# Last layer's head on the PE stream: dense2 split into halves and rescheduled around dense3 and inverse_x

A Trainium2 kernel in raw Bass, reviewed for correctness before it was run.

## The reference

~~~python
import numpy as np
import jax
import jax.numpy as jnp
def _softmax(x, axis=-1):
    return jax.nn.softmax(x, axis=axis)
def _gelu(x):
    return jax.nn.gelu(x, approximate=True)
def _silu(x):
    return jax.nn.silu(x)
def _sigmoid(x):
    return jax.nn.sigmoid(x)
def _layernorm(x, axis=-1, eps=1e-05):
    m = jnp.mean(x, axis=axis, keepdims=True)
    v = jnp.var(x, axis=axis, keepdims=True)
    return (x - m) / jnp.sqrt(v + eps)
def _scatter_add(tgt, idx, src, axis=0):
    return tgt.at[idx].add(src)
def _segment_sum(src, seg, n):
    return jax.ops.segment_sum(src, seg, n)
kernel_name = 'mk_vit_tower_cls_d1_tok_img256_r4_c111fc'
def setup_inputs(seed: int=0):
    np.random.seed(seed)
    _w = jnp.asarray
    def _rec_inputs():
        import jax
        import jax.numpy as jnp
        _rk = jax.random.key(seed)
        x = -0.000596345 + 1.00056 * jax.random.normal(jax.random.fold_in(_rk, 1), (128, 64, 64, 3), jnp.float32)
        cls_tok = 0.02 * jax.random.normal(jax.random.fold_in(_rk, 5), (1, 1, 64), jnp.float32)
        return (x, cls_tok)
    x, cls_tok = _rec_inputs()
    def _L0_tok_setup():
        import jax, jax.numpy as jnp
        import numpy as np
        B, H, W = (16, 64, 64)
        WIDTH, LAYERS, M1, M2 = (32, 4, 12, 12)
        EPS = 1e-05
        def layer_norm(x, g, b):
            mu = jnp.mean(x, axis=-1, keepdims=True)
            var = jnp.mean((x - mu) ** 2, axis=-1, keepdims=True)
            return (x - mu) * jax.lax.rsqrt(var + EPS) * g + b
        def gelu(x):
            return jax.nn.gelu(x, approximate=False)
        def spectral_conv(x, w1, w2):
            b, c, h, w = x.shape
            x_ft = jnp.fft.rfft2(x)
            out_ft = jnp.zeros((b, w1.shape[1], h, w // 2 + 1), dtype=x_ft.dtype)
            out_ft = out_ft.at[:, :, :M1, :M2].set(jnp.einsum('bixy,ioxy->boxy', x_ft[:, :, :M1, :M2], w1))
            out_ft = out_ft.at[:, :, -M1:, :M2].set(jnp.einsum('bixy,ioxy->boxy', x_ft[:, :, -M1:, :M2], w2))
            return jnp.fft.irfft2(out_ft, s=(h, w))
        key = jax.random.key(seed)
        ks = jax.random.split(key, 16)
        scale = 1.0 / (WIDTH * WIDTH)
        d = {'x': jax.random.normal(ks[0], (B, H, W, 3), jnp.float32), 'fc0_w': jax.random.normal(ks[1], (3, WIDTH), jnp.float32) * 0.5, 'fc0_b': jnp.zeros((WIDTH,), jnp.float32), 'ln0_g': jnp.ones((WIDTH,), jnp.float32), 'ln0_b': jnp.zeros((WIDTH,), jnp.float32), 'w1r': jax.random.uniform(ks[2], (LAYERS, WIDTH, WIDTH, M1, M2), jnp.float32) * scale, 'w1i': jax.random.uniform(ks[3], (LAYERS, WIDTH, WIDTH, M1, M2), jnp.float32) * scale, 'w2r': jax.random.uniform(ks[4], (LAYERS, WIDTH, WIDTH, M1, M2), jnp.float32) * scale, 'w2i': jax.random.uniform(ks[5], (LAYERS, WIDTH, WIDTH, M1, M2), jnp.float32) * scale, 'conv_w': jax.random.normal(ks[6], (LAYERS, WIDTH, WIDTH), jnp.float32) * (1.0 / np.sqrt(WIDTH)), 'conv_b': jnp.zeros((LAYERS, WIDTH), jnp.float32), 'ln_g': jnp.ones((LAYERS, WIDTH), jnp.float32), 'ln_b': jnp.zeros((LAYERS, WIDTH), jnp.float32), 'fc1_w': jax.random.normal(ks[7], (WIDTH, 128), jnp.float32) * (1.0 / np.sqrt(WIDTH)), 'fc1_b': jnp.zeros((128,), jnp.float32), 'fc2_w': jax.random.normal(ks[8], (128, 64), jnp.float32) * (1.0 / np.sqrt(128)), 'fc2_b': jnp.zeros((64,), jnp.float32), 'fc3_w': jax.random.normal(ks[9], (64, 1), jnp.float32) * (1.0 / np.sqrt(64)), 'fc3_b': jnp.zeros((1,), jnp.float32)}
        return d
    _L0_tok_all = _L0_tok_setup()
    _L0_tok_in = {k: v for k, v in _L0_tok_all.items() if k in ('fc0_w', 'fc0_b', 'ln0_g', 'ln0_b', 'w1r', 'w1i', 'w2r', 'w2i', 'conv_w', 'conv_b', 'ln_g', 'ln_b', 'fc1_w', 'fc1_b', 'fc2_w', 'fc2_b', 'fc3_w', 'fc3_b')}
    del _L0_tok_all
    def _L0_attn_setup():
        import jax, jax.numpy as jnp
        import numpy as np
        B, L, D, N, R = (8, 512, 64, 16, 16)
        key = jax.random.key(seed)
        ks = jax.random.split(key, 6)
        s = 0.02
        x = jax.random.normal(ks[0], (B, L, D), jnp.float32)
        W_xproj = jax.random.normal(ks[1], (R + 3 * N, D), jnp.float32) * s
        W_xbproj = jax.random.normal(ks[2], (R, D), jnp.float32) * s
        W_dt = jax.random.normal(ks[3], (D, R), jnp.float32) * s
        b_dt = jax.random.normal(ks[4], (D,), jnp.float32) * s
        A_log = jnp.log(jnp.broadcast_to(jnp.arange(1, N + 1, dtype=jnp.float32), (D, N)))
        D_skip = jnp.ones((D,), jnp.float32)
        W_out = jax.random.normal(ks[5], (D, D), jnp.float32) * s
        return dict(x=x, W_xproj=W_xproj, W_xbproj=W_xbproj, W_dt=W_dt, b_dt=b_dt, A_log=A_log, D_skip=D_skip, W_out=W_out)
    _L0_attn_all = _L0_attn_setup()
    _L0_attn_in = {k: v for k, v in _L0_attn_all.items() if k in ('W_xproj', 'W_xbproj', 'W_dt', 'b_dt', 'A_log', 'D_skip', 'W_out')}
    del _L0_attn_all
    def _L0_ffn_setup():
        import jax, jax.numpy as jnp
        import numpy as np
        B, T, C = (64, 96, 64)
        NH, NKV = (4, 2)
        HD = C // NH
        NREP = NH // NKV
        NE, TOPK = (8, 2)
        HID = int(8 / 3 * C)
        EPS_RMS = 1e-06
        def _rope_tables(t_len):
            inv_freq = 1.0 / 10000.0 ** (np.arange(0, HD, 2, dtype=np.float32) / HD)
            t = np.arange(t_len, dtype=np.float32)
            freqs = np.outer(t, inv_freq)
            emb = np.concatenate([freqs, freqs], axis=-1)
            return (jnp.asarray(np.cos(emb)), jnp.asarray(np.sin(emb)))
        def _rotate_half(x):
            h = x.shape[-1] // 2
            return jnp.concatenate([-x[..., h:], x[..., :h]], axis=-1)
        def _rmsnorm(v, w):
            return v * jax.lax.rsqrt(jnp.mean(v * v, axis=-1, keepdims=True) + EPS_RMS) * w
        key = jax.random.key(seed)
        ks = jax.random.split(key, 10)
        s = lambda k, shape: jax.random.normal(k, shape, jnp.float32) * 0.02
        return {'x': jax.random.normal(ks[0], (B, T, C), jnp.float32), 'ln1_w': jnp.ones((C,), jnp.float32), 'ln2_w': jnp.ones((C,), jnp.float32), 'wq': s(ks[1], (NH * HD, C)), 'wk': s(ks[2], (NKV * HD, C)), 'wv': s(ks[3], (NKV * HD, C)), 'wo': s(ks[4], (C, C)), 'router_w': s(ks[5], (NE, C)), 'w1': s(ks[6], (NE, HID, C)), 'w2': s(ks[7], (NE, C, HID)), 'w3': s(ks[8], (NE, HID, C))}
    _L0_ffn_all = _L0_ffn_setup()
    _L0_ffn_in = {k: v for k, v in _L0_ffn_all.items() if k in ('ln1_w', 'ln2_w', 'wq', 'wk', 'wv', 'wo', 'router_w', 'w1', 'w2', 'w3')}
    del _L0_ffn_all
    return {'x': x, 'cls_tok': cls_tok, 'L0_tok_fc0_w': _L0_tok_in['fc0_w'], 'L0_tok_fc0_b': _L0_tok_in['fc0_b'], 'L0_tok_ln0_g': _L0_tok_in['ln0_g'], 'L0_tok_ln0_b': _L0_tok_in['ln0_b'], 'L0_tok_w1r': _L0_tok_in['w1r'], 'L0_tok_w1i': _L0_tok_in['w1i'], 'L0_tok_w2r': _L0_tok_in['w2r'], 'L0_tok_w2i': _L0_tok_in['w2i'], 'L0_tok_conv_w': _L0_tok_in['conv_w'], 'L0_tok_conv_b': _L0_tok_in['conv_b'], 'L0_tok_ln_g': _L0_tok_in['ln_g'], 'L0_tok_ln_b': _L0_tok_in['ln_b'], 'L0_tok_fc1_w': _L0_tok_in['fc1_w'], 'L0_tok_fc1_b': _L0_tok_in['fc1_b'], 'L0_tok_fc2_w': _L0_tok_in['fc2_w'], 'L0_tok_fc2_b': _L0_tok_in['fc2_b'], 'L0_tok_fc3_w': _L0_tok_in['fc3_w'], 'L0_tok_fc3_b': _L0_tok_in['fc3_b'], 'L0_attn_W_xproj': _L0_attn_in['W_xproj'], 'L0_attn_W_xbproj': _L0_attn_in['W_xbproj'], 'L0_attn_W_dt': _L0_attn_in['W_dt'], 'L0_attn_b_dt': _L0_attn_in['b_dt'], 'L0_attn_A_log': _L0_attn_in['A_log'], 'L0_attn_D_skip': _L0_attn_in['D_skip'], 'L0_attn_W_out': _L0_attn_in['W_out'], 'L0_ffn_ln1_w': _L0_ffn_in['ln1_w'], 'L0_ffn_ln2_w': _L0_ffn_in['ln2_w'], 'L0_ffn_wq': _L0_ffn_in['wq'], 'L0_ffn_wk': _L0_ffn_in['wk'], 'L0_ffn_wv': _L0_ffn_in['wv'], 'L0_ffn_wo': _L0_ffn_in['wo'], 'L0_ffn_router_w': _L0_ffn_in['router_w'], 'L0_ffn_w1': _L0_ffn_in['w1'], 'L0_ffn_w2': _L0_ffn_in['w2'], 'L0_ffn_w3': _L0_ffn_in['w3']}
def reference(x, cls_tok, L0_tok_fc0_w, L0_tok_fc0_b, L0_tok_ln0_g, L0_tok_ln0_b, L0_tok_w1r, L0_tok_w1i, L0_tok_w2r, L0_tok_w2i, L0_tok_conv_w, L0_tok_conv_b, L0_tok_ln_g, L0_tok_ln_b, L0_tok_fc1_w, L0_tok_fc1_b, L0_tok_fc2_w, L0_tok_fc2_b, L0_tok_fc3_w, L0_tok_fc3_b, L0_attn_W_xproj, L0_attn_W_xbproj, L0_attn_W_dt, L0_attn_b_dt, L0_attn_A_log, L0_attn_D_skip, L0_attn_W_out, L0_ffn_ln1_w, L0_ffn_ln2_w, L0_ffn_wq, L0_ffn_wk, L0_ffn_wv, L0_ffn_wo, L0_ffn_router_w, L0_ffn_w1, L0_ffn_w2, L0_ffn_w3):
    import jax
    import jax.numpy as jnp
    def _L0_tok_ref(x, fc0_w, fc0_b, ln0_g, ln0_b, w1r, w1i, w2r, w2i, conv_w, conv_b, ln_g, ln_b, fc1_w, fc1_b, fc2_w, fc2_b, fc3_w, fc3_b):
        import jax, jax.numpy as jnp
        import numpy as np
        B, H, W = (16, 64, 64)
        WIDTH, LAYERS, M1, M2 = (32, 4, 12, 12)
        EPS = 1e-05
        def layer_norm(x, g, b):
            mu = jnp.mean(x, axis=-1, keepdims=True)
            var = jnp.mean((x - mu) ** 2, axis=-1, keepdims=True)
            return (x - mu) * jax.lax.rsqrt(var + EPS) * g + b
        def gelu(x):
            return jax.nn.gelu(x, approximate=False)
        def spectral_conv(x, w1, w2):
            b, c, h, w = x.shape
            x_ft = jnp.fft.rfft2(x)
            out_ft = jnp.zeros((b, w1.shape[1], h, w // 2 + 1), dtype=x_ft.dtype)
            out_ft = out_ft.at[:, :, :M1, :M2].set(jnp.einsum('bixy,ioxy->boxy', x_ft[:, :, :M1, :M2], w1))
            out_ft = out_ft.at[:, :, -M1:, :M2].set(jnp.einsum('bixy,ioxy->boxy', x_ft[:, :, -M1:, :M2], w2))
            return jnp.fft.irfft2(out_ft, s=(h, w))
        h = layer_norm(x @ fc0_w + fc0_b, ln0_g, ln0_b)
        h = jnp.transpose(h, (0, 3, 1, 2))
        for i in range(LAYERS):
            w1 = w1r[i] + 1j * w1i[i]
            w2 = w2r[i] + 1j * w2i[i]
            x1 = spectral_conv(h, w1, w2)
            x2 = jnp.einsum('bchw,oc->bohw', h, conv_w[i]) + conv_b[i][None, :, None, None]
            h = x1 + x2
            h = jnp.transpose(h, (0, 2, 3, 1))
            h = layer_norm(h, ln_g[i], ln_b[i])
            if i < LAYERS - 1:
                h = gelu(h)
            h = jnp.transpose(h, (0, 3, 1, 2))
        h = jnp.transpose(h, (0, 2, 3, 1))
        h = gelu(h @ fc1_w + fc1_b)
        h = gelu(h @ fc2_w + fc2_b)
        h = h @ fc3_w + fc3_b
        return h[..., 0]
    def _L0_attn_ref(x, W_xproj, W_xbproj, W_dt, b_dt, A_log, D_skip, W_out):
        import jax, jax.numpy as jnp
        import numpy as np
        B, L, D, N, R = (8, 512, 64, 16, 16)
        A = -jnp.exp(A_log)
        xf = jnp.flip(x, axis=1)
        x_dbl = x @ W_xproj.T
        delta_r, Bf, Bb, C = jnp.split(x_dbl, [R, R + N, R + 2 * N], axis=-1)
        delta = jax.nn.softplus(delta_r @ W_dt.T + b_dt)
        delta_b = jax.nn.softplus(xf @ W_xbproj.T @ W_dt.T + b_dt)
        deltaA = jnp.exp(delta[..., None] * A)
        dBu = delta[..., None] * Bf[..., None, :] * x[..., None] + delta_b[..., None] * Bb[..., None, :] * xf[..., None]
        def step(h, inp):
            dA, du, c = inp
            h = dA * h + du
            return (h, jnp.einsum('bdn,bn->bd', h, c))
        h0 = jnp.zeros((x.shape[0], D, N), x.dtype)
        _, ys = jax.lax.scan(step, h0, (jnp.swapaxes(deltaA, 0, 1), jnp.swapaxes(dBu, 0, 1), jnp.swapaxes(C, 0, 1)))
        y = jnp.swapaxes(ys, 0, 1)
        y = y + x * D_skip + xf * D_skip
        return y @ W_out.T
    def _L0_ffn_ref(x, ln1_w, ln2_w, wq, wk, wv, wo, router_w, w1, w2, w3):
        import jax, jax.numpy as jnp
        import numpy as np
        B, T, C = (64, 96, 64)
        NH, NKV = (4, 2)
        HD = C // NH
        NREP = NH // NKV
        NE, TOPK = (8, 2)
        HID = int(8 / 3 * C)
        EPS_RMS = 1e-06
        def _rope_tables(t_len):
            inv_freq = 1.0 / 10000.0 ** (np.arange(0, HD, 2, dtype=np.float32) / HD)
            t = np.arange(t_len, dtype=np.float32)
            freqs = np.outer(t, inv_freq)
            emb = np.concatenate([freqs, freqs], axis=-1)
            return (jnp.asarray(np.cos(emb)), jnp.asarray(np.sin(emb)))
        def _rotate_half(x):
            h = x.shape[-1] // 2
            return jnp.concatenate([-x[..., h:], x[..., :h]], axis=-1)
        def _rmsnorm(v, w):
            return v * jax.lax.rsqrt(jnp.mean(v * v, axis=-1, keepdims=True) + EPS_RMS) * w
        Bx, Tx, Cx = x.shape
        h = _rmsnorm(x, ln1_w)
        q = (h @ wq.T).reshape(Bx, Tx, NH, HD).transpose(0, 2, 1, 3)
        k = (h @ wk.T).reshape(Bx, Tx, NKV, HD).transpose(0, 2, 1, 3)
        v = (h @ wv.T).reshape(Bx, Tx, NKV, HD).transpose(0, 2, 1, 3)
        cos, sin = _rope_tables(Tx)
        cos, sin = (cos[None, None], sin[None, None])
        q = q * cos + _rotate_half(q) * sin
        k = k * cos + _rotate_half(k) * sin
        k = jnp.repeat(k, NREP, axis=1)
        v = jnp.repeat(v, NREP, axis=1)
        scores = jnp.einsum('bhtd,bhsd->bhts', q, k) / jnp.sqrt(jnp.float32(HD))
        causal = jnp.tril(jnp.ones((Tx, Tx), dtype=bool))
        scores = jnp.where(causal[None, None], scores, jnp.float32(-1e+30))
        att = jax.nn.softmax(scores, axis=-1)
        y = jnp.einsum('bhts,bhsd->bhtd', att, v).transpose(0, 2, 1, 3).reshape(Bx, Tx, Cx)
        x = x + y @ wo.T
        flat = _rmsnorm(x, ln2_w).reshape(-1, Cx)
        probs = jax.nn.softmax(flat @ router_w.T, axis=-1)
        tp, ti = jax.lax.top_k(probs, TOPK)
        tp = tp / (jnp.sum(tp, axis=-1, keepdims=True) + 1e-09)
        weights = jnp.sum(tp[..., None] * jax.nn.one_hot(ti, NE, dtype=flat.dtype), axis=1)
        out = jnp.zeros_like(flat)
        for e in range(NE):
            hh = jax.nn.silu(flat @ w1[e].T) * (flat @ w3[e].T)
            out = out + weights[:, e:e + 1] * (hh @ w2[e].T)
        return x + out.reshape(Bx, Tx, Cx)
    h = _L0_tok_ref(x, L0_tok_fc0_w, L0_tok_fc0_b, L0_tok_ln0_g, L0_tok_ln0_b, L0_tok_w1r, L0_tok_w1i, L0_tok_w2r, L0_tok_w2i, L0_tok_conv_w, L0_tok_conv_b, L0_tok_ln_g, L0_tok_ln_b, L0_tok_fc1_w, L0_tok_fc1_b, L0_tok_fc2_w, L0_tok_fc2_b, L0_tok_fc3_w, L0_tok_fc3_b)
    h = jnp.concatenate([jnp.broadcast_to(cls_tok, (h.shape[0], 1, h.shape[2])), h], axis=1)
    h = h + _L0_attn_ref(_layernorm(h, axis=-1), L0_attn_W_xproj, L0_attn_W_xbproj, L0_attn_W_dt, L0_attn_b_dt, L0_attn_A_log, L0_attn_D_skip, L0_attn_W_out)
    h = h + _L0_ffn_ref(_layernorm(h, axis=-1), L0_ffn_ln1_w, L0_ffn_ln2_w, L0_ffn_wq, L0_ffn_wk, L0_ffn_wv, L0_ffn_wo, L0_ffn_router_w, L0_ffn_w1, L0_ffn_w2, L0_ffn_w3)
    return h
_drawn_inputs = setup_inputs
def setup_inputs(seed=0):
    import zlib
    import numpy as np
    out = dict(_drawn_inputs(seed))
    spreads = {'L0_tok_fc0_b': (0.0, 0.1),
     'L0_tok_ln0_g': (1.0, 0.2),
     'L0_tok_ln0_b': (0.0, 0.1),
     'L0_tok_conv_b': (0.0, 0.1),
     'L0_tok_ln_g': (1.0, 0.2),
     'L0_tok_ln_b': (0.0, 0.1),
     'L0_tok_fc1_b': (0.0, 0.1),
     'L0_tok_fc2_b': (0.0, 0.1),
     'L0_attn_D_skip': (1.0, 0.2),
     'L0_ffn_ln1_w': (1.0, 0.6),
     'L0_ffn_ln2_w': (1.0, 0.6)}
    factors = {'L0_tok_w1r': 8.0,
     'L0_tok_w1i': 8.0,
     'L0_tok_w2r': 8.0,
     'L0_tok_w2i': 8.0,
     'L0_attn_W_xbproj': 8.0,
     'L0_attn_W_dt': 8.0,
     'L0_attn_b_dt': 8.0,
     'L0_attn_A_log': 8.0,
     'L0_ffn_wq': 8.0,
     'L0_ffn_wk': 8.0,
     'L0_ffn_wv': 8.0,
     'L0_ffn_wo': 8.0,
     'L0_ffn_router_w': 8.0,
     'L0_ffn_w1': 8.0,
     'L0_ffn_w2': 8.0,
     'L0_ffn_w3': 8.0}
    for name, (base, spread) in spreads.items():
        noise = np.random.default_rng([zlib.crc32(name.encode()), seed]).standard_normal(out[name].shape)
        drawn = base * np.exp(spread * noise) if base else spread * noise
        out[name] = jnp.asarray(drawn.astype(out[name].dtype))
    for name, factor in factors.items():
        out[name] = (out[name] * factor).astype(out[name].dtype)
    return out
~~~

## The kernel before

This version passed the check below.

Parts that the change does not touch are left out, as marked.

~~~python
from collections import namedtuple
from contextlib import ExitStack
import concourse.bass as bass
import numpy as np
from concourse import mybir
F32 = mybir.dt.float32
ACT = mybir.ActivationFunctionType
ALU = mybir.AluOpType
AX = mybir.AxisListType
NI = 128
S = 64
C = 32
LAYERS = 4
NK = 13
NY = 12
T26 = 2 * NK
B24 = 2 * NY
PX = 2048
CH = 512
MODE = 4 * C
EPS = 1e-5
def constants():
# ... lines 23 to 78 left out
def build_tokenizer(nc, io, place, h0, debug=None):
    pairs = NI // 2
    halves = pairs // 2
    with ExitStack() as ctx:
        def sb(name, shape):
            return ctx.enter_context(nc.sbuf_tensor("sb_" + name, shape, F32))
        def sem(name):
            return ctx.enter_context(nc.semaphore(name))
# ... lines 87 to 90 left out
        act_d = nc.dram_tensor("act_scratch", (pairs, 128, PX), F32).ap()
        x_d = nc.dram_tensor("spectrum_in", (NI, NY, 4 * C * NK), F32).ap()
        y_d = nc.dram_tensor("spectrum_out", (NI, 8 * NY, 8 * T26), F32).ap()
# ... lines 94 to 143 left out
        H = [ctx.enter_context(nc.psum_tensor(f"H{j}", [128, CH], F32)) for j in range(4)]
        TC = ctx.enter_context(nc.psum_tensor("TC", [128, CH], F32))
        TP = ctx.enter_context(nc.psum_tensor("TP", [128, CH], F32))
        M = [ctx.enter_context(nc.psum_tensor(f"M{j}", [128, CH], F32)) for j in range(2)]
# ... lines 148 to 203 left out
        GROUPS = [(0, 4), (4, 4), (8, 4), (12, 1)]
# ... lines 205 to 454 left out
            def turn(pr):
                e.wait_ge(gathered, 2 * pr + 2)
                if not front:
                    at_least(e, f1_ready, 2 * pr)
                    at_least(e, f2_ready, pr)
                for u in range(2):
                    for b in range(4):
                        at = 128 * (4 * u + b)
                        mm = e.transpose(M[u][:, 128 * b:128 * b + 116], spread[0:116, at:at + 128],
                                         const("ident")[0:116, 0:116])
                    mm.then_inc(f1_done, 1)
            def forward_y(pr):
                e.wait_ge(f1_ready, 2 * pr + 2)
                for i in range(2):
                    src = f1_sb[:, :].rearrange("p (c i t) -> p c i t", c=16, i=2)[:, :, i, :]
                    mm = e.matmul(M[1][64 * i:64 * i + 48, 0:16 * T26], const("f2"), src, start=True, stop=True,
                                  skip_group_check=True)
                mm.then_inc(f2_done, 1)
            if front:
                conv(0)
            if back2:
                forward_y(it - 2)
            if front:
                inverse_x(0)
            if back:
                to_channels(g0 - 4, 1 - p, 0)
                forward_x(0, it - 1)
            if front:
                inverse_x(1)
                conv(1)
            if back:
                to_channels(g0 - 3, 1 - p, 1)
                forward_x(1, it - 1)
            if front:
                inverse_y(0)
                inverse_y(1)
            if back:
                to_channels(g0 - 2, 1 - p, 2)
                forward_x(2, it - 1)
            if front:
                conv(2)
                conv(3)
            if back:
                to_channels(g0 - 1, 1 - p, 3)
                forward_x(3, it - 1)
            if front:
                inverse_y(2)
                inverse_y(3)
            if back:
                turn(it - 1)
            if not front:
                forward_y(it - 1)
        def act_mid(e, P, p, front, back, back2):
            it = 2 * P + p
            g0 = 4 * it
            gelu = ACT.Gelu
            def squares(j):
                e.wait_ge(h_ready, g0 + j + 1)
                at_least(e, var_ready, g0 + j - 1)
                e.activation(square[j % 2][:, :].rearrange("p (y c) -> p y c", c=C + 1)[:, :, 0:C],
                             H[j][:, :].rearrange("p (y c) -> p y c", c=C), ACT.Square,
                             scale=float(C) ** -0.5).then_inc(sq_ready, 1)
            def gelus(c, k):
                e.wait_ge(affine_ready, c + 1 - 4 * pairs)
                at_least(e, fx_done, c - 1)
                e.activation(act_px[k % 2][:, :], unit[k % 2][:, :], gelu).then_inc(px_ready, 1)
            def gather(half, pr):
                e.wait_ge(fx_done, 4 * pr + 2 * half + 2)
                at_least(e, f1_done, 2 * pr)
                e.activation(spread[0:116, :].rearrange("p (c y) -> p c y", c=16)[:, :, 32 * half:32 * half + 32],
                             TP[0:116, :].rearrange("p (c y) -> p c y", c=16), ACT.Copy).then_inc(gathered, 1)
            def frequencies(u, pr):
                e.wait_ge(f1_done, 2 * pr + u + 1)
                e.activation(f1_sb[:, 416 * u:416 * u + 416].rearrange("p (c t) -> p c t", c=8),
                             M[u][:, :].rearrange("p (c t) -> p c t", c=8)[:, :, 0:52],
                             ACT.Copy).then_inc(f1_ready, 1)
            def spectrum(q, pr, stored):
                e.wait_ge(f2_done, pr + 1)
                at_least(e, st_x[q], stored)
                e.activation(f2_sb[q][:, :], M[1][0:112, 0:16 * T26], ACT.Copy).then_inc(f2_ready, 1)
            def channels_out(c, q, k):
                e.wait_ge(tc_ready, c + 1)
                if k == 0:
                    at_least(e, st_a[q], 16 * (P if p else P - 1))
                e.activation(act_out[q][:, 512 * k:512 * k + 512], TC[:, :], ACT.Copy).then_inc(act_ready, 1)
            def intermediate(u):
                e.wait_ge(a_done, 2 * it + u + 1)
                v = v_sb[:, :].rearrange("r (y g c) -> r g y c", g=8, c=4)[:, 4 * u:4 * u + 4]
                e.activation(v, M[u][0:116, :].rearrange("r (g y c) -> r g y c", g=4, c=4),
                             ACT.Copy).then_inc(v_ready, 1)
            if back2:
                frequencies(0, it - 2)
                frequencies(1, it - 2)
            if back:
                gelus(g0 - 4, 0)
            if back2:
                spectrum(p, it - 2, 32 * (P - 1))
            if front:
                intermediate(0)
            if back:
                gelus(g0 - 3, 1)
                channels_out(g0 - 4, 1 - p, 0)
            if front:
                intermediate(1)
            if back:
                gelus(g0 - 2, 2)
                channels_out(g0 - 3, 1 - p, 1)
                gather(0, it - 1)
            if front:
                squares(0)
                squares(1)
            if back:
                gelus(g0 - 1, 3)
                channels_out(g0 - 2, 1 - p, 2)
                channels_out(g0 - 1, 1 - p, 3)
                gather(1, it - 1)
            if front:
                squares(2)
                squares(3)
            else:
                frequencies(0, it - 1)
                frequencies(1, it - 1)
                spectrum(1 - p, it - 1, 32 * (P if p else P - 1))
        def dve_mid(e, P, p, front, back, back2):
            it = 2 * P + p
            g0 = 4 * it
            def variance(j):
                e.wait_ge(sq_ready, g0 + j + 1)
                e.tensor_reduce(var[j][:, :], square[j % 2][:, :].rearrange("p (y c) -> p y c", c=C + 1), AX.X,
                                ALU.add).then_inc(var_ready, 1)
            def normal(c, k):
                rows = unit[k % 2][:, :].rearrange("p (y c) -> p y c", c=C)
                e.wait_ge(rstd_ready, c + 1)
                at_least(e, px_ready, c - 1)
                e.tensor_tensor(rows, H[k][:, :].rearrange("p (y c) -> p y c", c=C),
                                rstd[k][:, :].unsqueeze(2).to_broadcast([128, 16, C]), ALU.mult).then_inc(unit_ready, 1)
                e.wait_ge(unit_ready, c + 1)
                e.tensor_tensor(rows, rows, gain_row[:, :].unsqueeze(1).to_broadcast([128, 16, C]),
                                ALU.mult).then_inc(scaled, 1)
                e.wait_ge(scaled, c + 1)
                e.tensor_tensor(rows, rows, shift_row[:, :].unsqueeze(1).to_broadcast([128, 16, C]),
                                ALU.add).then_inc(affine_ready, 1)
            if back:
                normal(g0 - 2, 2)
                normal(g0 - 1, 3)
            for j in range(4):
                if front and j == 2:
                    normal(g0, 0)
                if front and j % 2 == 0:
                    variance(j)
                    variance(j + 1)
                if front and j == 3:
                    normal(g0 + 1, 1)
        FC1 = (M[0], M[1], TP, H[3])
        def pe_last(e, P, p, front, back, back2, layer):
            it = 2 * P + p
            g0 = 4 * it
            local = it - PAIRS0
            def inverse_x(u):
                if u == 0:
                    e.wait_ge(zl[p], 32 * (P - halves + 1))
                    at_least(e, head_ready, 2 * local - 3)
                else:
                    e.wait_ge(v_ready, 2 * it + 1)
                gb = const("gb").rearrange("q (h t n) -> q t h n", h=2, t=2)
                for g in range(4):
                    z = z_in[p][:, 52 * (4 * u + g):52 * (4 * u + g) + 52]
                    for t in range(2):
                        mm = e.matmul(H[2][64 * t:64 * t + 52, 128 * g:128 * g + 128], z, gb[:, t], start=True,
                                      stop=True, skip_group_check=True)
                mm.then_inc(a_done, 1)
            def conv(j):
                if j == 0:
                    e.wait_ge(ld[p], 16 * (P + 1))
                    e.wait_ge(y_s, 48 * (layer + 1))
                at_least(e, unit_ready, g0 + j - 1)
                for u in range(4):
                    b = 4 * j + u
                    e.matmul(H[j % 2][:, 128 * u:128 * u + 128], act_in[p][:, 128 * b:128 * b + 128],
                             conv_block[:, :], start=(u == 0), stop=False, skip_group_check=True)
            def inverse_y(j):
                if j == 0:
                    e.wait_ge(v_ready, 2 * it + 2)
                at = 64 * (j % 2)
                e.matmul(H[j % 2][:, :], const("ga")[at:at + 52, :], v_sb[at:at + 52, CH * (j // 2):CH * (j // 2) + CH],
                         start=False, stop=True, skip_group_check=True).then_inc(h_ready, 1)
            def to_channels(c, k):
                e.wait_ge(unit_ready, c + 1)
                at_least(e, act_ready, c)
                for u in range(4):
                    mm = e.transpose(TC[:, 128 * u:128 * u + 128], unit[k % 2][:, 128 * u:128 * u + 128],
                                     const("ident"))
                mm.then_inc(tc_ready, 1)
            def dense1_of(c, q, k):
                e.wait_ge(act_ready, c + 1)
                at_least(e, fc2_act, 2 * (c - HEAD0))
                for r in range(4):
                    e.matmul(FC1[r][:, :], fc1_scaled[32 * r:32 * r + 32, :],
                             act_out[q][32 * r:32 * r + 32, 512 * k:512 * k + 512],
                             start=True, stop=True).then_inc(fc1_done, 1)
            def dense2_of(c):
                for w in range(2):
                    e.wait_ge(fc1_act, 4 * (c - HEAD0) + 2 * w + 2)
                    for v in range(2):
                        mm = e.matmul(FC1[w][64 * v:64 * v + 64, :], fc2_w[:, :], dense1[2 * w + v][:, :],
                                      start=True, stop=True, skip_group_check=True)
                    mm.then_inc(fc2_done, 1)
            def dense3_of(c):
                e.wait_ge(fc2_act, 2 * (c - HEAD0) + 2)
                for w in range(4):
                    mm = e.matmul(H[2][32 * w:32 * w + 32, :], fc3_pad[:, :], dense2[w][:, :],
                                  start=True, stop=True, skip_group_check=True)
                mm.then_inc(fc3_done, 1)
            if front:
                inverse_x(0)
            if back:
                dense1_of(g0 - 4, 1 - p, 0)
                to_channels(g0 - 3, 1)
            if front:
                inverse_x(1)
            if back2:
                if front:
                    e.wait_ge(v_ready, 2 * it + 2)
                else:
                    e.wait_ge(head_ready, 2 * local - 3)
                dense3_of(g0 - 5)
            if back:
                dense2_of(g0 - 4)
            if front:
                conv(0)
            if back:
                dense1_of(g0 - 3, 1 - p, 1)
            if front:
                conv(1)
            if back:
                to_channels(g0 - 2, 2)
            if front:
                inverse_y(0)
                inverse_y(1)
            if back:
                dense2_of(g0 - 3)
                to_channels(g0 - 1, 3)
                dense1_of(g0 - 2, 1 - p, 2)
                at_least(e, head_ready, 2 * local - 2)
                dense3_of(g0 - 3)
                dense2_of(g0 - 2)
            if front:
                conv(2)
            if back:
                dense1_of(g0 - 1, 1 - p, 3)
            if front:
                conv(3)
                to_channels(g0, 0)
                inverse_y(2)
                inverse_y(3)
            if back:
                dense2_of(g0 - 1)
            if not front:
                e.wait_ge(head_ready, 2 * local - 1)
                dense3_of(g0 - 1)
        def act_last(e, P, p, front, back, back2):
            it = 2 * P + p
            g0 = 4 * it
            def intermediate(u):
                e.wait_ge(a_done, 2 * it + u + 1)
                v = v_sb[:, :].rearrange("r (y g c) -> r g y c", g=8, c=4)[:, 4 * u:4 * u + 4]
                e.activation(v, H[2][0:116, :].rearrange("r (g y c) -> r g y c", g=4, c=4),
                             ACT.Copy).then_inc(v_ready, 1)
            def squares(j):
                e.wait_ge(h_ready, g0 + j + 1)
                at_least(e, var_ready, g0 + j - 1)
                e.activation(square[j % 2][:, :].rearrange("p (y c) -> p y c", c=C + 1)[:, :, 0:C],
                             H[j % 2][:, :].rearrange("p (y c) -> p y c", c=C), ACT.Square,
                             scale=float(C) ** -0.5).then_inc(sq_ready, 1)
            def dense1_of(c, rows=range(4)):
                for r in rows:
                    e.wait_ge(fc1_done, 4 * (c - HEAD0) + r + 1)
                    e.activation(dense1[r][:, :], FC1[r][:, :], ACT.Gelu, bias=fc1_shifted[:, 0:1],
                                 scale=1.0).then_inc(fc1_act, 1)
            def dense2_of(c, k):
                for w in range(2):
                    e.wait_ge(fc2_done, 2 * (c - HEAD0) + w + 1)
                    e.activation(dense2[2 * (k % 2) + w][:, :], FC1[w][:, :], ACT.Gelu, bias=fc2_bias[:, 0:1],
                                 scale=1.0).then_inc(fc2_act, 1)
            if front:
                intermediate(0)
            if back:
                dense1_of(g0 - 4, (0, 1))
            if front:
                intermediate(1)
            if back:
                dense1_of(g0 - 4, (2, 3))
                dense2_of(g0 - 4, 0)
                dense1_of(g0 - 3)
            if front:
                squares(0)
                squares(1)
            if back:
                dense2_of(g0 - 3, 1)
                dense1_of(g0 - 2)
                dense2_of(g0 - 2, 2)
                dense1_of(g0 - 1)
            if front:
                squares(2)
                squares(3)
            if back:
                dense2_of(g0 - 1, 3)
        def dve_last(e, P, p, front, back, back2):
            it = 2 * P + p
            g0 = 4 * it
            local = it - PAIRS0
            def variance(j):
                e.wait_ge(sq_ready, g0 + j + 1)
                e.tensor_reduce(var[j][:, :], square[j % 2][:, :].rearrange("p (y c) -> p y c", c=C + 1), AX.X,
                                ALU.add).then_inc(var_ready, 1)
            def normal(c, k):
                e.wait_ge(rstd_ready, c + 1)
                at_least(e, tc_ready, c - 1)
                e.tensor_tensor(unit[k % 2][:, :].rearrange("p (y c) -> p y c", c=C),
                                H[k % 2][:, :].rearrange("p (y c) -> p y c", c=C),
                                rstd[k][:, :].unsqueeze(2).to_broadcast([128, 16, C]), ALU.mult).then_inc(unit_ready, 1)
            def channels_out(c, q, k):
                e.wait_ge(tc_ready, c + 1)
                e.tensor_copy(act_out[q][:, 512 * k:512 * k + 512], TC[:, :]).then_inc(act_ready, 1)
            def copy_heads(half, ago):
                e.wait_ge(fc3_done, 2 * (local - ago) + half + 1)
                at_least(e, st_h[half], 32 * (local - ago))
                e.tensor_scalar(head_rows[half][:, :], H[2][:, :], fc3_bias[:, 0:1], None,
                                ALU.add).then_inc(head_ready, 1)
            if back:
                channels_out(g0 - 3, 1 - p, 1)
                normal(g0 - 2, 2)
            if back2:
                copy_heads(1, 2)
            if back:
                normal(g0 - 1, 3)
                channels_out(g0 - 2, 1 - p, 2)
            if front:
                variance(0)
                variance(1)
            if back:
                channels_out(g0 - 1, 1 - p, 3)
                copy_heads(0, 1)
            if front:
                normal(g0, 0)
                normal(g0 + 1, 1)
                channels_out(g0, p, 0)
                variance(2)
                variance(3)
            else:
                copy_heads(1, 1)
        def pool_step(e, P, p, front):
            g0 = 8 * P + 4 * p
            if not front:
                return
            for j in range(4):
                e.wait_ge(var_ready, g0 + j + 1)
                e.tensor_tensor(rstd[j][:, :], var[j][:, :], minus_half[:, :], ALU.pow).then_inc(rstd_ready, 1)
        def since(eng, s, before, n):
            if not isinstance(n, int) or n > 0:
                eng.wait_ge(s, before + n)
        def sp_mix_load(e, m, p, layer):
            q, ky = 2 * m + p, 2 * m + p
            if not (isinstance(m, int) and m == 0):
                since(e, w_cen_s, NY * layer, q - 1)
                e.dma_start(w_raw[p][:, :], io["w_mix"][layer, ky]).then_inc(w_in[p], 16)
            since(e, xt_pe, 4 * NY * layer, 4 * (q - 1))
            e.dma_start(x_in[p][:, :], x_d[:, ky, :]).then_inc(x_inq[p], 16)
        def sp_mix_store(e, m, p, layer):
            ky = 2 * m + p
            e.wait_ge(y_s, 4 * NY * layer + 4 * ky + 4)
            e.dma_start(y_d.rearrange("n (y q) f -> n y q f", q=8)[:, ky], y_sb[p][:, :].rearrange("n (q f) -> n q f", q=8)).then_inc(y_out[p], 16)
        COMBINED = (TC, TP, M[0], M[1])
        def pe_combine(e, m, p, layer):
            q, q0 = 2 * m + p, NY * layer
            e.wait_ge(w_cen_s, q0 + q + 1)
            for s in range(4):
                since(e, w_mix_s, 4 * q0, 4 * (q - 1) + s + 1)
                e.matmul(COMBINED[s][:, 0:NK * C], const("combine")[:, 128 * s:128 * s + 128], w_cen[p][:, :],
                         start=True, stop=True).then_inc(combined, 1)
        def pe_mix(e, m, p, layer, more):
            q, q0 = 2 * m + p, NY * layer
            zero = isinstance(m, int) and q == 0
            e.wait_ge(x_inq[p], 16 * (NY // 2 * layer + m + 1))
            xv = x_in[p][:, :].rearrange("n (m k) -> n m k", k=NK)
            def turn(s):
                k0, n = GROUPS[s]
                since(e, xt_s, 4 * q0, 4 * q + s - 1)
                for k in range(k0, k0 + n):
                    mm = e.transpose(H[s % 2][:, NI * (k - k0):NI * (k - k0) + NI], xv[:, :, k],
                                     const("ident")[0:NI, 0:NI])
                mm.then_inc(xt_pe, 1)
            turn(0)
            for s, (k0, n) in enumerate(GROUPS):
                if s < 3:
                    turn(s + 1)
                e.wait_ge(xt_s, 4 * (q0 + q) + s + 1)
                e.wait_ge(w_mix_s, 4 * (q0 + q) + 4)
                since(e, y_s, 4 * q0, 4 * q + s - 1)
                for k in range(k0, k0 + n):
                    dc = zero and k == 0
                    mm = e.matmul(H[2 + s % 2][0:NI, 128 * (k - k0):128 * (k - k0) + 128],
                                  x_t[s % 2][:, NI * (k - k0):NI * (k - k0) + NI],
                                  w_mix[p][:, 128 * k:128 * k + 128], start=True, stop=not dc, skip_group_check=True)
                    if dc:
                        mm = e.matmul(H[2][0:NI, 0:2 * C], bias_cols[:, 0:NI], const("center_dc"),
                                      start=False, stop=True, skip_group_check=True)
                mm.then_inc(y_pe, 1)
                if more and s == 1:
                    pe_combine(e, m + p, 1 - p, layer)
        def act_mix(e, m, p, layer):
            q, q0 = 2 * m + p, NY * layer
            def turned(s):
                n = GROUPS[s][1]
                e.wait_ge(xt_pe, 4 * (q0 + q) + s + 1)
                since(e, y_pe, 4 * q0, 4 * q + s - 1)
                e.activation(x_t[s % 2][:, 0:NI * n], H[s % 2][:, 0:NI * n], ACT.Copy).then_inc(xt_s, 1)
            turned(0)
            for s, (k0, n) in enumerate(GROUPS):
                if s < 3:
                    turned(s + 1)
                e.wait_ge(y_pe, 4 * (q0 + q) + s + 1)
                if s == 0:
                    since(e, y_out[p], 16 * (NY // 2) * layer, 16 * m)
                e.activation(y_sb[p][:, :].rearrange("n (q k a) -> n k q a", k=NK, a=2)[:, k0:k0 + n],
                             H[2 + s % 2][0:NI, 0:128 * n].rearrange("n (k q a) -> n k q a", k=n, a=2),
                             ACT.Copy).then_inc(y_s, 1)
        def dve_center(e, m, p, layer):
# ... lines 883 to 1139 left out
T = S + 1
D = S
NS = 16
R = 16
NH, HD, NKV = 4, 16, 2
NE = 8
HID = 170
PARTS = 3
HP = -(-HID // PARTS)
Q = 4
GI = 2 * Q
TOK = Q * T
def block_tables():
# ... lines 1153 to 1163 left out
    t["cos"] = np.tile(np.cos(emb).T, (2 * NH, 1))
    t["sin"] = np.tile(np.sin(emb).T, (2 * NH, 1))
    t["heads"] = np.tile(np.kron(np.eye(NH), np.ones((HD, 1))), (2, 1)) * HD ** -0.5
    t["head"] = np.tile(np.kron(np.eye(NH), np.ones((HD, 1))), (2, 1))
    t["causal"] = np.where(np.tril(np.ones((T, T), bool)), 0.0, -1e30)
    t["image"] = np.kron(np.eye(2), np.ones((D, 1)))
    t["order"] = np.tile((NE - np.arange(NE))[None, :], (T, 1))
# ... lines 1171 to 1232 left out
def build_block(nc, io, tplace, wplace, eplace, h0, out):
    groups = NI // GI
    with ExitStack() as ctx:
        def sb(name, shape):
            return ctx.enter_context(nc.sbuf_tensor("blk_" + name, shape, F32))
        def sem(name):
            return ctx.enter_context(nc.semaphore("b_" + name))
# ... lines 1240 to 1252 left out
        CHUNKS = 4
        NC = NS // CHUNKS
        WIDE = NC * TOK
# ... lines 1256 to 1306 left out
        B = [ctx.enter_context(nc.psum_tensor(f"bank{j}", [128, 512], F32)) for j in range(8)]
        bc_d = nc.dram_tensor("scan_rows", (groups, 2, D * TOK), F32).ap()
        PER = dict(
# ... lines 1310 to 1339 left out
        IMAGES = [(q, i) for q in range(Q) for i in range(2)]
        SLOTS = PARTS * (NE + 1)
        SCORE_AT, MASK_AT = 1, 2
        SHIFT_AT = (6, 10)
        EXP_AFTER = 10
        SUM_AT = (11, 12)
        WEIGHT_AT = (12, 13)
        TURN_AT = 13
        WO_AT, X2_AT, H1_AT = 22, 23, 25
        KEYS_AT = (0, 2, 4, 6)
        DRIVE_AT = (4, 8, 13, 16)
        SCAN_AT = (11, 15, 18, 20)
        READ_AT = (14, 17, 19, 21)
        SKIP_AT = 9
        OUT_AT = (16, 19, 21, 23)
        MEAN_AT, VARIANCE_AT = 23, 24
# ... lines 1356 to 1981 left out
_TOKENIZER = ['x', 'fc0_w', 'fc0_b', 'ln0_g', 'ln0_b', 'conv_w', 'conv_b', 'ln_g', 'ln_b', 'fc1_w', 'fc1_b',
              'fc2_w', 'fc2_b', 'fc3_w', 'fc3_b']
_OUTS = [((NI, T, D), 'float32')]
def build(nc, io, out, place, block_place, weight_place, expert_place):
    h0 = nc.dram_tensor("tokens", (NI, S, S), F32).ap()
    build_tokenizer(nc, io, place, h0)
    build_block(nc, io, block_place, weight_place, expert_place, h0, out)
def kernel(**inputs):
# ... lines 1990 to 2002 left out
    for name, v in laid.items():
        v = _np.ascontiguousarray(v)
        arrays[f"in_{name}_dram"] = v
        io[name] = nc.dram_tensor(f"in_{name}_dram", v.shape, _mybir.dt.from_np(v.dtype), kind="ExternalInput").ap()
    outs = [nc.dram_tensor(f"out_{i}_dram", shape, _mybir.dt.from_np(_np.dtype(dtype)), kind="ExternalOutput").ap()
# ... lines 2008 to 2012 left out
~~~

## The change

The second head matmul of a chunk works in two independent halves, each needing only two of the four `dense1` Gelus. `dense2_of` gains a `halves` argument, so that half 0 of chunk `g0 - 4` can be issued right after `inverse_x(1)`, while ScalarE is still busy with the second `intermediate` and the last two `dense1` rows. Half 1 keeps its place after `dense3_of(g0 - 5)`. The aim is to fill a PE gap spent on `v_ready` and to let ScalarE start the second Gelu sooner.

~~~diff
--- before.py
+++ after.py
@@ -651,10 +651,10 @@
                 for r in range(4):
                     e.matmul(FC1[r][:, :], fc1_scaled[32 * r:32 * r + 32, :],
                              act_out[q][32 * r:32 * r + 32, 512 * k:512 * k + 512],
                              start=True, stop=True).then_inc(fc1_done, 1)
-            def dense2_of(c):
-                for w in range(2):
+            def dense2_of(c, halves=range(2)):
+                for w in halves:
                     e.wait_ge(fc1_act, 4 * (c - HEAD0) + 2 * w + 2)
                     for v in range(2):
                         mm = e.matmul(FC1[w][64 * v:64 * v + 64, :], fc2_w[:, :], dense1[2 * w + v][:, :],
                                       start=True, stop=True, skip_group_check=True)
@@ -671,16 +671,18 @@
                 dense1_of(g0 - 4, 1 - p, 0)
                 to_channels(g0 - 3, 1)
             if front:
                 inverse_x(1)
+            if back:
+                dense2_of(g0 - 4, (0,))
             if back2:
                 if front:
                     e.wait_ge(v_ready, 2 * it + 2)
                 else:
                     e.wait_ge(head_ready, 2 * local - 3)
                 dense3_of(g0 - 5)
             if back:
-                dense2_of(g0 - 4)
+                dense2_of(g0 - 4, (1,))
             if front:
                 conv(0)
             if back:
                 dense1_of(g0 - 3, 1 - p, 1)
~~~

## The check

The check is the build for the chip, then a run in the instruction-level simulator with its race detector on. The run must end, and the outputs must be finite and agree with the reference within bounds. The ways it can end:

A. it passes
B. a data race: two accesses to the same memory (SBUF, PSUM or DRAM) that nothing orders, a PSUM bank conflict among them
C. a semaphore race: a wait that different increments can meet, or an increment or clear that is not ordered with a wait and can change what the wait sees
D. deadlock or hang: instructions wait on each other for ever, whether the build finds the cycle, the simulator stops, or the run times out
E. NaN or inf turns up in an output or on the way
F. wrong values: finite, but they differ from the reference by more than the check allows
G. a read of memory that was never written or still holds another tile's data, or an access out of bounds
H. the build refuses the kernel: no space, an operand or instruction that the hardware rules do not allow, or a check of the builder such as low-precision accumulation
I. the chip stops the program with an error

## The review, before the run

The arithmetic is unchanged. Only half 0 of `dense2_of(g0 - 4)` moves, from behind `dense3_of(g0 - 5)` to in front of it. The question is what its old place was ordering.

**`dense2` in SBUF (highest risk).** ScalarE writes `dense2[2 * (k % 2) + w]`. Chunks with k = 0 and k = 2 therefore share buffers 0 and 1, and k = 1 and k = 3 share 2 and 3. PE's `dense3_of(c)` reads all four. For c = g0-5 these hold chunk g0-6 (k = 2, buffers 0 and 1) and chunk g0-5 (k = 3, buffers 2 and 3) of the previous step.

The next writer of buffers 0 and 1 is ScalarE's `dense2_of(g0 - 4, 0)`. Its only wait is `e.wait_ge(fc2_done, 2 * (c - HEAD0) + w + 1)`. No wait names `fc3_done` or any other sign that dense3 has read the buffers. The reuse was protected by PE program order: both `fc2_done` increments for g0-4 came after dense3 of g0-5. The later reuse at k = 2 has the same form, with `dense3_of(g0 - 3)` before `dense2_of(g0 - 2)`.

Let n = 2(g0-4-HEAD0). After the change:
- PE: half 0 raises `fc2_done` to n+1, then PE waits for `v_ready`, then dense3 reads `dense2[0..3]`, then half 1 raises `fc2_done` to n+2.
- ScalarE: `intermediate(1)`, `dense1` rows 2 and 3, wait `fc2_done` >= n+1, write `dense2[0]`, wait n+2, write `dense2[1]`.

`dense2[1]` is still safe, because n+2 follows dense3. `dense2[0]` is not: n+1 is reached before dense3 is issued.

Other possible orderings of that write:
- `a_done` 2it+2 comes from `inverse_x(1)`, before dense3.
- `fc1_done` for rows 2 and 3 comes from `dense1_of(g0 - 4)`, before dense3.
- `v_ready` runs from ScalarE to PE. It releases dense3 but does not hold ScalarE back.
- dense3's own wait, `fc2_act` >= 2(g0-5-HEAD0)+2 = n, covers the old data only.

So the read of `dense2[0]` by dense3 and its overwrite by the Gelu of chunk g0-4 are unordered. Timing probably favours the read, since two Gelus separate `v_ready` from the write. No semaphore enforces that. On the draining step without `front`, PE waits for `head_ready` 2*local-3 instead, and this does not restrain ScalarE either. The conflict exists on every step with `back2`.

**PSUM M[0] (FC1[0]).** Half 0 waits for `fc1_act` 4(c-HEAD0)+2, so rows 0 and 1 have been read out. The next writer, `dense1_of(g0 - 3)`, waits for `fc2_act` 2(g0-3-HEAD0). Safe. While half 0 writes M[0], ScalarE reads H[2], TP or H[3], which are other banks.

**PSUM H[2].** With `front`, dense3 still waits for `v_ready` 2it+2, after both intermediates have read H[2]. Without `front`, the `head_ready` wait is unchanged. Safe.

**`dense1` buffers.** Half 0 reads `dense1[0]` and `dense1[1]`. ScalarE rewrites them in `dense1_of(g0 - 3)` only after `fc1_done` of that chunk, which PE issues after both halves. Safe.

**Deadlock.** Half 0 needs ScalarE's `intermediate(0)` and `dense1` rows 0 and 1, all fed by PE work already issued. The later `v_ready` wait needs only `intermediate(1)`, fed by `inverse_x(1)`. No cycle.

**Counts.** `halves=range(2)` preserves the other calls, and `(0,)` plus `(1,)` gives the same two `fc2_done` increments in order. `fc2_done` has one incrementing engine and so does `fc2_act`. ScalarE may raise `fc2_act` to n+1 early, but dense3 asks for n, so the wait stays sound.

**Shapes, bounds, numerics.** Operands and slices are the same. When `back2` is false there is no `dense3_of(g0 - 5)` between the halves, so the split has no effect.

Least trusted place: `dense2_of(g0 - 4, (0,))` standing ahead of `dense3_of(g0 - 5)`, because of `dense2[0]`.

Chances: A 6%, B 87%, C 2%, D 2%, E 0.5%, F 1.5%, G 0.5%, H 0.3%, I 0.2%.

Forecast: B.

## The result

The version failed with a data race.

~~~text
RaceCondition: Single-core race (core 0)
WRITE(sb_dense2_0) without proper synchronization with prior op READ(sb_dense2_0) which is PE instruction #17608, but this WRITE is only synchronized with PE instructions through #17607.
Prior Instruction I-2864 :  PE Matmult wait:S[fc2_act]>=R[PE_tmp_2861] out=[dt.float32@H2_set:[[512, 32], [1, 512]]] in=[dt.float32@sb_dense2_0_set:[[512, 128], [1, 512]], dt.float32@sb_fc3_pad_set:[[32, 128], [1, 32]]] start_tensor_calc=True stop_tensor_calc=True tile_size=(128, 32) tile_position=(0, 0) 
Current Instruction I-4496 : ACT Activation wait:S[fc2_done]>=R[Activation_tmp_4493] out=[dt.float32@sb_dense2_0_set:[[512, 128], [1, 512]]] in=[dt.float32@M0_set:[[512, 128], [1, 512]], dt.float32@sb_fc2_bias_set:[[1, 128], [1, 1]], 1, 0] func=ActivationFunctionType.Gelu  update:S[fc2_act]++1
~~~

## The repair

A later version passed the same check. Against the failing version:

~~~diff
--- before.py
+++ after.py
@@ -740,18 +740,20 @@
                                  scale=1.0).then_inc(fc2_act, 1)
             if front:
                 intermediate(0)
             if back:
                 dense1_of(g0 - 4, (0, 1))
             if front:
                 intermediate(1)
             if back:
                 dense1_of(g0 - 4, (2, 3))
+                if back2:
+                    e.wait_ge(fc3_done, 2 * (it - PAIRS0) - 2)
                 dense2_of(g0 - 4, 0)
                 dense1_of(g0 - 3)
             if front:
                 squares(0)
                 squares(1)
             if back:
                 dense2_of(g0 - 3, 1)
                 dense1_of(g0 - 2)
                 dense2_of(g0 - 2, 2)
~~~

## Why

**The fault.** `dense2` is four SBUF buffers shared by alternating chunks. ScalarE writes `dense2[2 * (k % 2) + w]`, so k = 0 and k = 2 both use buffers 0 and 1. PE's `dense3_of` reads all four. At the top of a step, `dense3_of(g0 - 5)` still has to read buffers 0 and 1, which hold chunk g0-6.

The next writer of buffer 0 is ScalarE's `dense2_of(g0 - 4, 0)` with w = 0. Its only wait is `e.wait_ge(fc2_done, 2 * (c - HEAD0) + w + 1)`, and nothing on that path waited for `fc3_done`. Before the change this was enough, because PE issued all of `dense2_of(g0 - 4)` after `dense3_of(g0 - 5)`. A `fc2_done` increment for chunk g0-4 therefore implied that dense3 had finished reading.

The change puts `dense2_of(g0 - 4, (0,))` ahead of `dense3_of(g0 - 5)`. With n = 2(g0-4-HEAD0), the order is:

- PE half 0 raises `fc2_done` to n+1.
- PE then waits for `v_ready` (or `head_ready` when there is no `front`), and only then issues dense3.
- ScalarE needs n+1, and nothing that waits for dense3, to overwrite `dense2[0]`.

`dense2[1]` needs n+2. That increment comes from half 1, after dense3, so it stayed ordered.

**The message.** The prior read is a matmul from `sb_dense2_0` and `sb_fc3_pad` into `H2` at `tile_position=(0, 0)`, which is dense3 with w = 0. The current write is a Gelu from `M0` into `sb_dense2_0` that waits on `fc2_done`, which is `dense2_of` with w = 0 and even k.

The k = 2 case is ordered, since PE issues `dense3_of(g0 - 3)` before `dense2_of(g0 - 2)`. The pair is therefore `dense3_of(g0 - 5)` against `dense2_of(g0 - 4, 0)`. The write is "only synchronized with PE instructions through #17607" and the read is #17608. This fits a signal on half 0 with dense3's first matmul directly behind it.

**The repair.** ScalarE now executes `e.wait_ge(fc3_done, 2 * (it - PAIRS0) - 2)` just before `dense2_of(g0 - 4, 0)`. Each head pair raises `fc3_done` twice, for its chunks 1 and 3. Chunk g0-5 is chunk 3 of local pair local-2, so the count after its dense3 is 2(local-2)+2 = 2·local-2. That is exactly the awaited value, and it is also the one `copy_heads(1, 2)` waits for.

The increment is on dense3's last matmul, so it covers all four reads. The guard `if back2` matches the steps that issue this dense3. This cures the race by ordering the overwrite after the read. The two added lines are the whole repair, and the early half 0 on PE stays.

**No cycle from the new wait.** In ScalarE's code the wait stands after `intermediate(1)` and after all four `dense1` rows. PE's dense3 stands after half 0, which needs `dense1` rows 0 and 1. It also needs `v_ready` from `intermediate(1)` or `head_ready` from VectorE, and `fc2_act` from the previous step. ScalarE has already done its share of these when it waits. The passing run agrees.

**Not settled.** The gain left after the repair is not measured: ScalarE's first `dense2` Gelu now waits for dense3 again.

## On a chip

The hazard is real on a chip: the Trainium skill's "Trainium Architecture — The Big Picture" says engines run in parallel and synchronise only through semaphores, and the code has none between dense3's read and the Gelu's write. If PE fell behind, dense3 could read chunk g0-4's values from `dense2[0]` in place of chunk g0-6's and give wrong head outputs, and nothing in the code would report it. In steps with `front`, two Gelus stand between the signal that frees dense3 and the overwrite, so the read may usually win; no chip run is shown.

## The review in hindsight

The review named the fault and the letter. The deciding step was to ask what the old position of `dense2_of(g0 - 4)` had been ordering, and to find the answer in another engine's buffer: "The reuse was protected by PE program order". Counting `fc2_done` as n+1 and n+2 then separated the unsafe `dense2[0]` from the safe `dense2[1]`, and the tool flagged `sb_dense2_0`.

It also went through the other possible orderings (`a_done`, `fc1_done`, `v_ready`, dense3's `fc2_act`) before calling the pair unordered. Its remark that timing probably favours the read did not soften the forecast, which is right for a detector that asks for an ordering edge and not for a lucky one.

## What to carry to other kernels

When an instruction that signals a semaphore is moved earlier on its engine, list everything that stood before it and is now behind it. Any consumer of that semaphore may have relied on the signal to mean that those earlier reads or writes were done. For each buffer the consumer overwrites, recompute the count it waits for and check that the last reader has still finished before that increment fires. If it has not, wait on the reader's own completion semaphore, as the repair does with `fc3_done`, and check that the new wait closes no cycle.
